# A change to a kernel

A Trainium2 kernel in raw Bass. Each change is traced through the code before it is run; then its result is given, and at the end why.

## The inputs

From the reference program:

~~~python
kernel_name = 'mk_gnn_preln_d2_gnn_r32_a3cde5'
~~~

The reference program's inputs, by name, type and shape:

~~~text
x: float32 [3125, 128]
src: int32 [100000]
dst: int32 [100000]
edge_weight: float32 [100000]
L0_gnn_ln1_g: float32 [128]
L0_gnn_ln1_b: float32 [128]
L0_gnn_W_head: float32 [128, 128]
L0_gnn_W_tail: float32 [128, 128]
L0_gnn_W_ent: float32 [128, 128]
L0_gnn_attn: float32 [1, 8, 16]
L0_gnn_ln2_g: float32 [128]
L0_gnn_ln2_b: float32 [128]
L0_gnn_W_ff1: float32 [512, 128]
L0_gnn_b_ff1: float32 [512]
L0_gnn_W_ff2: float32 [128, 512]
L0_gnn_b_ff2: float32 [128]
L1_gnn_W0: float32 [128, 128]
L1_gnn_b0: float32 [128]
L1_gnn_W1: float32 [128, 128]
L1_gnn_b1: float32 [128]
L1_gnn_W2: float32 [128, 128]
L1_gnn_b2: float32 [128]
~~~

## The kernel

This version passes the check below. Parts that the changes do not touch are left out, as marked.

~~~python
from contextlib import ExitStack
import concourse.bass as bass
from concourse import mybir
F32 = mybir.dt.float32
BF16 = mybir.dt.bfloat16
I32 = mybir.dt.int32
ALU = mybir.AluOpType
ACT = mybir.ActivationFunctionType
AX = mybir.AxisListType
P = 128
N_NODES = 3125
N_EDGES = 100000
F = 128
BN = 125
NB = N_NODES // BN
HEADS, HD = 8, 16
D_FF = 4 * F
FFC = D_FF // P
HOPS, ALPHA, SLOPE, EPS = 5, 0.15, 0.2, 1e-5
LAYERS = 3
TILES = -(-N_EDGES // P)
CHUNKS = 16
ITEM_COUNT = N_EDGES // P + NB
G = 4
SLOTS = 4
PER_ITER = G * SLOTS
ITEMS = -(-ITEM_COUNT // PER_ITER) * PER_ITER
ITERS = ITEMS // PER_ITER
GROUPS = ITERS * SLOTS
# ... lines 30 to 32 left out
KB = -(-ITEMS // P)
BANK = 512
BPB = BANK // F
BANKS = -(-NB // BPB)
BIG = 1e30
EVEN = BN // 16 * 16
EVEN_TILES = TILES // 16 * 16
PAD_ITEMS = ITEMS - ITEM_COUNT
FULL_ITERS = ITERS - PAD_ITEMS
# ... lines 42 to 44 left out
WN = 5
# ... lines 46 to 48 left out
BG = 4
BSLOTS = SLOTS // 2
BUILD_HOPS = HOPS - 1
KW = -(-WIN_ITEM_COUNT // P)
WIN_ITEMS = KW * P
BUILD_ITERS = WIN_ITEMS // (BUILD_HOPS * BSLOTS * BG)
CELL = NB * WN
# ... lines 56 to 58 left out
RING = 5
# ... lines 60 to 66 left out
PROJ = [(q // 2 * BANKS + q % 2 * BPB, min(NB, q // 2 * BANKS + (BPB if q % 2 == 0 else BANKS))) for q in range(7)]
assert PROJ[0][0] == 0 and PROJ[-1][1] == NB and all(p[1] == q[0] for p, q in zip(PROJ, PROJ[1:])) and 2 * BPB - 1 == BANKS
SCANS = 4
EXP_PARTS = 3
RADIX_BITS = 6
RADIX = 1 << RADIX_BITS
# ... lines 73 to 79 stand in the diff
    return k * BPB, min(NB, (k + 1) * BPB)
PARTS = ((0, (BANKS + 1) // 2), ((BANKS + 1) // 2, BANKS))
def part_buckets(part):
    return part[0] * BPB, min(NB, part[1] * BPB)
def gnn_stack(nc, a, out):
    ctx = ExitStack()
    with ctx:
        def sb(name, shape, dt=F32):
            return ctx.enter_context(nc.sbuf_tensor(name, shape, dt))
        def sem(name):
            return ctx.enter_context(nc.semaphore(name))
        def dram(name, shape, dt=F32):
            return nc.dram_tensor(name, shape, dt, kind="Internal").ap()
        tab_he = dram("tab_he", (P * NB, 2 * F))
        edge_fe = dram("edge_fe", (P, ITEMS, F))
        tab_f = dram("tab_f", (P * NB, F))
        FIELDS = ("src", "dst", "edge_weight")
        srt = dram("sorted", (TILES, len(FIELDS), P), I32)
        plain = [dram("sorted_" + n, (TILES, P), I32) for n in FIELDS]
        packed = [dram(f"packed{k}", (TILES * P, 4)) for k in range(SORT_PASSES)]
# ... lines 100 to 105 stand in the diff
        ps = ctx.enter_context(nc.psum_tensor("ps", [P, 8 * BANK], F32))
        def bank(k, n=BANK):
            return ps[:, k * BANK:k * BANK + n]
# ... lines 109 to 114 left out
        ex_it = sb("ex_it", [P, ITEMS, HEADS])
# ... lines 116 to 122 left out
        zeros = sb("zeros", [1, BANK], BF16)
# ... lines 124 to 150 left out
        item_b = sb("item_b", [P, KB], I32)
        ge = sb("ge", [P, KB, NB])
        grp_i = sb("grp_i", [P, 2, GB * G], I32)
        grp_f = sb("grp_f", [P, 2, GB * G])
        grp_hot = sb("grp_hot", [P, GB * G, NB])
        ends = sb("ends", [P, 4])
# ... lines 157 to 162 stand in the diff
        assert L == ITEMS * HEADS
        KEY_MAIN = L - P
# ... lines 165 to 172 left out
        x_sb, na, nb_pad = node
        nb_ = nb_pad[:, 0:NB]
        turned_flat = part(NB * BN)
        hT = turned_flat
        hot_t = turned_flat[0:BN, 0:2 * G * P].rearrange("p (s g e) -> p s g e", s=2, g=G)
# ... lines 178 to 183 stand in the diff
        hot_b = hot_flat[:, 0:SLOTS * G * BN // 2].bitcast(BF16).rearrange("p (s f g) -> p s f g", s=SLOTS, g=G)
        iota_g = hT[:, 0:BN * G // 2].bitcast(BF16).rearrange("p (f g) -> p f g", g=G)
        dloc_b = hT[:, BN * G // 2:BN * G // 2 + KB * P // 2].bitcast(BF16)
        item_deg = ex_it[:].rearrange("p i h -> p (i h)")[:, 0:GB * BN * G].rearrange("p (k n g) -> p k n g", k=GB, g=G)
        dst_all = ga_flat[:, 0:TILES].bitcast(I32)
# ... lines 189 to 192 left out
        row_i = [row_all[:, :, n * P:(n + 1) * P] for n in range(2)]
        row_w = U[:, 0:3 * KB * P].rearrange("p (k n) -> p k n", k=KB)[:, :, 2 * P:3 * P]
        row_f = [ga_flat[:, TILES + k * KB * P:TILES + (k + 1) * KB * P].rearrange("p (k e) -> p k e", e=P) for k in range(3)]
        row_b = nb_.rearrange("p b f -> p (b f)")[:, 0:KB * P].rearrange("p (k e) -> p k e", e=P)
# ... lines 197 to 239 left out
        ex_flat = ex_it[:].rearrange("p i h -> p (i h)")
        ring = [ex_flat[:, 0:wide], ex_flat[:, wide:2 * wide], fe_a[:].rearrange("p b f -> p (b f)")[:, 0:wide],
                x_sb.rearrange("p b f -> p (b f)")[:, 0:wide], ga_flat[:, 0:wide]]
        def cells_of(u):
# ... lines 244 to 249 stand in the diff
        win_rows_in = sem("win_rows_in")
        win_rows_ready = sem("win_rows_ready")
# ... lines 252 to 260 left out
        acc_ready = sem("acc_ready")
        acc_out = [sem(f"acc_out{u}") for u in range(BSLOTS)]
# ... lines 263 to 277 left out
        masks_set = sem("masks_set")
# ... lines 279 to 283 left out
        rows_ready = sem("rows_ready")
# ... lines 285 to 321 left out
        got = [sem(f"got{k}") for k in range(SLOTS)]
        got_first = [sem(f"got_first{k}") for k in range(SLOTS)]
        got_second = [sem(f"got_second{k}") for k in range(SLOTS)]
# ... lines 325 to 329 left out
        sums_out = sem("sums_out")
        gcn_done = sem("gcn_done")
        msgs_ready = sem("msgs_ready")
        groups_done = sem("groups_done")
# ... lines 334 to 361 left out
        x_again = sem("x_again")
        x_used = sem("x_used")
        y_out = sem("y_out")
        def staged_before(s):
            return GROUPS + AHEAD + (s - 1) * GROUPS
        def got_at(s, r, k, r0):
            each = G if s == 0 else G - 2
# ... lines 369 to 380 stand in the diff
            return GROUPS + 1 + 2 * s * GROUPS
        def item_of(r, k, ahead=0):
            return r * PER_ITER + (k + ahead) * G
        def win_item(s, r, u, j=0):
            return r * (BSLOTS * BG) + ((s - 1) * BUILD_ITERS * BSLOTS * BG + u * BG + j)
        def steps_before(s):
            return (s - 1) * BUILD_ITERS * BSLOTS
# ... lines 388 to 402 left out
        def nodes_of(table):
            return table.rearrange("(b p) f -> p b f", p=BN)
# ... lines 405 to 409 left out
        def _(sp):
# ... lines 411 to 435 left out
            sp.sem_inc(edges_sorted, 1)
# ... lines 437 to 441 left out
            sp.wait_ge(rows_ready, 2)
            steps = P // CHUNKS
# ... lines 444 to 453 stand in the diff
                    sp.dma_start(win_d.rearrange("(k p) -> p k", p=P), win_f[:, 0, :],
# ... lines 455 to 459 left out
                with sp.Fori(r0, r1) as r:
                    for k in range(SLOTS):
# ... lines 462 to 467 stand in the diff
            with sp.Fori(0, ITERS) as r:
                for k in range(SLOTS):
                    sp.wait_ge(groups_done, r * SLOTS + (k + 1))
                    sp.dma_start(ga[:, k], edge_fe[:, bass.ds(item_of(r, k), G), :]).then_inc(loaded[k], 16)
            for u in range(BSLOTS):
                sp.sem_inc(acc_out[u], 16 * BG)
            sp.wait_ge(targets_ready, 1)
            for n in range(HOPS):
                if n:
                    with sp.Fori(0, BUILD_ITERS) as r:
                        for u in range(BSLOTS):
                            _, to = nc.values_load_multi_w_load_instructions(
                                target[0:1, bass.ds(win_item(n, r, u), BG)], engines=(sp.engine,), min_val=0,
                                max_val=WINDOWS + WIN_SPARE - 1, skip_runtime_bounds_check_because=WHY_WINDOWS)
                            sp.wait_ge(acc_ready, r * BSLOTS + (steps_before(n) + u + 2))
# ... lines 483 to 485 left out
                if n < HOPS - 1:
                    b0, b1 = part_buckets(PARTS[0])
                    sp.wait_ge(sums_out, n * BANKS + PARTS[0][1])
                    sp.dma_start(rows_of(tab_f)[:, b0:b1], na[:, b0:b1]).then_inc(table_out, 16)
            for u in range(BSLOTS):
                sp.wait_ge(acc_out[u], 16 * BG * (BUILD_HOPS * BUILD_ITERS + 1))
# ... lines 492 to 499 left out
            for u in range(RING):
# ... lines 501 to 504 left out
                if u == 4:
                    sp.wait_ge(ff2_done, BANKS)
# ... lines 507 to 518 left out
            for k in range(BANKS):
                b0, b1 = bank_buckets(k)
                sp.wait_ge(next_out, (LAYERS - 1) * NB + b1)
                sp.dma_start(nodes_of(out)[:, b0:b1], na[0:BN, b0:b1]).then_inc(y_out, 16)
            sp.wait_ge(y_out, 16 * BANKS)
            sp.wait_ge(table_out, 16 * (2 + TABLES * len(PARTS)))
        @block.gpsimd
        def _(pool):
            pool.memset(ident[:], 0.0).then_inc(masks_set, 1)
            pool.wait_ge(masks_set, 1)
            pool.affine_select(out=ident[:], in_=ident[:], compare_op=ALU.not_equal, fill=1.0, base=0,
                               pattern=[[-1, P]], channel_multiplier=1).then_inc(masks_set, 1)
            pool.iota(iota_p[:], pattern=[[1, P]], base=0, channel_multiplier=0,
                      allow_small_or_imprecise_dtypes=True).then_inc(masks_set, 1)
            pool.iota(item_t[:], pattern=[[P, KB]], base=0, channel_multiplier=1).then_inc(masks_set, 1)
            pool.iota(thr[:, 0, :], pattern=[[1, NB + 1]], base=1, channel_multiplier=0,
# ... lines 535 to 540 stand in the diff
                      base=G * (P - 1), channel_multiplier=-G).then_inc(masks_set, 1)
            pool.memset(slide[:], 0.0).then_inc(masks_set, 1)
            pool.wait_ge(masks_set, MASKS)
# ... lines 544 to 548 left out
            with pool.If(pool.value_load(disorder[0:1, 0:1], min_val=0, max_val=TILES * P) != 0):
# ... lines 550 to 553 left out
                pool.affine_select(out=s_lower, in_=s_lower, compare_op=ALU.is_gt, fill=0.0, base=0,
                                   pattern=[[1, P]], channel_multiplier=-1).then_inc(sort_masks, 1)
                for n in range(SORT_PASSES):
                    with pool.Fori(0, TILES) as r:
                        pool.wait_ge(sort_ranked, r + (n * TILES + 1))
                        pool.sem_inc(sort_begun, 1)
# ... lines 560 to 565 left out
            for k in range(KB):
                pool.indirect_dma_start(row_all[:, k, :], None, tiles,
                                        bass.IndirectOffsetOnAxis(ap=item_t[:, k:k + 1], axis=0)).then_inc(rows_in, 16)
            def gather_pass(before, table, to, r0=0, r1=ITERS):
                with pool.Fori(r0, r1) as r:
# ... lines 571 to 577 stand in the diff
                                bass.IndirectOffsetOnAxis(ap=stage[:, k, j:j + 1], axis=0)).then_inc(landed[k], 16)
            pool.wait_ge(table_out, 2 * 16)
            gather_pass(0, tab_he, ga_wide, 0, WIN_GATHER_AT)
            pool.wait_ge(win_known, 1)
            for k in range(KW):
                pool.indirect_dma_start(win_all[:, k, :].bitcast(I32), None, tiles,
                                        bass.IndirectOffsetOnAxis(ap=win_t[:, k:k + 1], axis=0)).then_inc(win_rows_in, 16)
# ... lines 585 to 603 left out
            chain(g.tensor_tensor(of_steps[1], of_steps[0], spares, ALU.subtract))
            chain(g.tensor_tensor(wrow[0:1, :-1], win_same[0:1, 1:], wtmp[:, :-1], ALU.mult))
            chain(g.tensor_copy(wrow[0:1, WIN_ITEMS - 1:], wtmp[:, WIN_ITEMS - 1:]))
            chain(g.tensor_tensor(wtmp, wtmp, wrow[0:1], ALU.subtract))
            chain(g.tensor_tensor(of_steps[1], of_steps[1], spares, ALU.add))
# ... lines 609 to 616 stand in the diff
                c0, c1 = part_buckets(part)
                act.wait_ge(var_ready, n)
                nc.scalar.activation(stat[0:BN, 2, c0:c1], stat[0:BN, 1, c0:c1], ACT.Sqrt).then_inc(std_ready, 1)
            def turn_out(n, part):
                for k in range(*part):
                    b0, b1 = bank_buckets(k)
                    act.wait_ge(turned, n * BANKS + k + 1)
                    nc.scalar.copy(hT[:, b0 * BN:b1 * BN], bank(k, (b1 - b0) * BN)).then_inc(turned_out, 1)
            def stage_group(r, k, ahead=0):
                to = (k + ahead) % SLOTS
                nc.scalar.copy(stage[:, to, :], src_it[:, bass.ds(item_of(r, k, ahead), G)]).then_inc(staged, 1)
            def stage_pass(s):
                with act.Fori(0, ITERS) as r:
# ... lines 630 to 635 stand in the diff
            loads += [(ff1_raw[:], a["L0_gnn_W_ff1"].rearrange("(c p) f -> p c f", p=P)),
                      (ff2_raw[:], a["L0_gnn_W_ff2"]),
# ... lines 638 to 645 left out
            for to, of in loads:
                act.dma_start(to, of, allow_slow_non_contiguous=True).then_inc(consts_in, 16)
            std(1)
            for n, part_ in enumerate(PARTS):
                std(2 + n, part_)
                turn_out(0, part_)
                if n == 0:
# ... lines 653 to 658 stand in the diff
                    nc.scalar.copy(to[0:BN, b0:b1, :], proj_view(q, col)).then_inc(proj_out, 1)
            act.wait_ge(src_ready, 1)
# ... lines 661 to 663 left out
            nc.scalar.copy(item_deg.rearrange("p k n g -> p k (n g)"), ps[:, 0:GB * BANK].rearrange(
# ... lines 665 to 681 left out
            for r0, r1 in cut(WIN_TURN_AT, *range(KEY_LOAD_AT, KEY_LOAD_AT + 5), ITERS):
                if r0 == KEY_LOAD_AT:
                    act.wait_ge(key_out, 16 * (P // CHUNKS))
                    act.wait_ge(win_out, 64)
                if KEY_LOAD_AT <= r0 < KEY_LOAD_AT + 4:
                    for c in range((r0 - KEY_LOAD_AT) * KEY_PER_ITER, (r0 - KEY_LOAD_AT + 1) * KEY_PER_ITER):
                        own = item_key_d[c].rearrange("r e -> (r e)")
                        act.dma_start(key[c * HEADS:(c + 1) * HEADS, :],
                                      own[0:KEY_MAIN].partition_broadcast(HEADS)).then_inc(key_in, 16)
                        act.dma_start(key_last[c * HEADS:(c + 1) * HEADS, :],
                                      own[KEY_MAIN:L].partition_broadcast(HEADS)).then_inc(key_in, 16)
# ... lines 693 to 695 left out
            for n in range(-(-CI // BPB)):
                j0, j1 = n * BPB, min(CI, (n + 1) * BPB)
                act.wait_ge(score_turned, n + 1)
                nc.scalar.copy(e_sc[:, j0 * P:j1 * P], bank(n % BANKS, (j1 - j0) * P)).then_inc(score_out, 1)
# ... lines 700 to 708 left out
            for n in range(EXP_PARTS):
                act.wait_ge(shifted, EXP_PARTS + n + 1)
# ... lines 711 to 718 stand in the diff
            for s in range(1, HOPS):
# ... lines 720 to 729 stand in the diff
            for part_ in PARTS:
                if part_[0]:
                    turn_out(1, part_)
                for q in range(*part_):
                    b0, b1 = bank_buckets(q)
                    n = (b1 - b0) * BN
# ... lines 736 to 752 left out
        def _(pe):
            def clear(banks):
                for k in banks:
                    nc.tensor.matmul(bank(k), zeros[:, 0:P], zeros[:], start=True, stop=False, skip_group_check=True)
# ... lines 757 to 769 stand in the diff
                            mm.then_inc(cell_sums, 1)
                        buckets = buckets_of(pe, item_of(r, k))
                        pe.wait_ge(msgs_ready, r * (2 * SLOTS) + (msgs_before(s) + 2 * (k + 1)))
                        for j, b in enumerate(buckets):
                            if s == 1:
                                nc.tensor.matmul(ps[0:BN, bass.ds(b + W_SUMS, 1)], hot[:, k, j, :],
                                                 w_it[:, bass.ds(r * PER_ITER + (k * G + j), 1)],
                                                 start=False, stop=False, skip_group_check=True)
                            mm = nc.tensor.matmul(ps[0:BN, bass.ds(b * F, F)], hot[:, k, j, :], ga[:, k, j, :],
                                                  start=False, stop=False, skip_group_check=True)
                        mm.then_inc(groups_done, 1)
            def turn(n, rows_, part):
                pe.wait_ge(h_ready, len(PARTS) * n + PARTS.index(part) + 1)
                for k in range(*part):
                    b0, b1 = bank_buckets(k)
# ... lines 785 to 788 left out
            pe.sem_inc(groups_done, SLOTS)
            pe.sem_inc(hots_used, SLOTS)
            pe.wait_ge(masks_set, MASKS)
# ... lines 792 to 827 left out
            for q, (b0, b1) in enumerate(PROJ):
# ... lines 829 to 831 left out
                for b in range(b0, b1):
                    mm = nc.tensor.matmul(bank(q % 2 * BPB + b - b0, 3 * F)[0:BN], hT[:, b * BN:(b + 1) * BN], w_qkv[:],
# ... lines 834 to 849 left out
            for k in range(GB * G):
                mm = nc.tensor.matmul(small[0:BN, 0:NB], item_deg[:, k // G, :, k % G], grp_hot[:, k, :],
# ... lines 852 to 855 left out
            def score_groups(r0, r1):
                with pe.Fori(r0, r1) as r:
                    for k in range(SLOTS):
# ... lines 859 to 865 left out
                        for j, b in enumerate(buckets):
                            mm = nc.tensor.matmul(bank(2 + k % 2)[:, j * F:(j + 1) * F], hot_t[:, k % 2, j, :],
# ... lines 868 to 919 left out
            for part_ in PARTS:
# ... lines 921 to 924 left out
                for q in range(*part_):
                    b0, b1 = bank_buckets(q)
# ... lines 927 to 935 left out
                    for b in range(b0, b1):
                        for c in range(FFC):
                            mm = nc.tensor.matmul(bank(4 + q % 2)[0:BN, (b - b0) * F:(b - b0 + 1) * F],
# ... lines 939 to 943 left out
            for k in range(BANKS):
                pe.wait_ge(turned_out, 2 * BANKS + k + 1)
                b0, b1 = bank_buckets(k)
                for b in range(b0, b1):
                    mm = nc.tensor.matmul(bank(k)[0:BN, (b - b0) * F:(b - b0 + 1) * F],
# ... lines 949 to 958 left out
            for n in range(LAYERS):
                rows_ = (nb_, na)[n % 2]
                if n:
                    pe.wait_ge(next_out, n * NB)
                with pe.Fori(0, NB // RING) as r:
                    for u in range(RING):
                        pe.wait_ge(loops_in, r * RING + (n * NB + u + 1))
                        cells = cells_of(u)
                        for b in range(NB):
                            mm = nc.tensor.matmul(bank(u, BN).rearrange("p (w d) -> p w d", d=WN), rows_[0:BN, b, :],
# ... lines 969 to 974 left out
        def _(dve):
            count = [0]
            def link(ins):
                count[0] += 1
                ins.then_inc(dve_link, 1)
                dve.wait_ge(dve_link, count[0])
# ... lines 981 to 983 left out
            def layernorm(to, x, scratch, n, part=(0, BANKS)):
                c0, c1 = part_buckets(part)
                to, x, scratch = (y[0:BN, c0:c1] for y in (to, x, scratch))
# ... lines 987 to 1000 left out
            def onehots(to, r, k, ahead=0):
                return v.tensor_tensor(to[:, (k + ahead) % SLOTS],
                                       dloc[:, bass.ds(item_of(r, k, ahead), G)].unsqueeze(2).to_broadcast([P, G, BN]),
                                       iota_bn.unsqueeze(1).to_broadcast([P, G, BN]), ALU.is_equal)
            def message_pass(s):
                if s == 0:
# ... lines 1007 to 1014 stand in the diff
                i = win_item(s, r, u)
                v.tensor_tensor(hot_p[:, u], win_p[:, bass.ds(i, BG)].unsqueeze(2).to_broadcast([P, BG, P]),
                                iota_p[:].unsqueeze(1).to_broadcast([P, BG, P]), ALU.is_equal)
                for j in range(BG):
                    i = win_item(s, r, u, j)
                    ins = v.tensor_scalar(prod[:, u, j, :], iota_bn, win_b[:, bass.ds(i, 1)], win_w[:, bass.ds(i, 1)],
                                          ALU.is_equal, ALU.mult)
                ins.then_inc(prod_ready, 1)
            def build_sums(s, r, u):
                dve.wait_ge(cell_sums, r * BSLOTS + (steps_before(s) + u + 1))
                dve.wait_ge(acc_out[u], r * (16 * BG) + 16 * BG * ((s - 1) * BUILD_ITERS + 1))
                for j in range(BG):
                    before = win_acc[:, u, j - 1, 0:CELL] if j else win_acc[:, (u - 1) % BSLOTS, BG - 1, 0:CELL]
                    ins = v.scalar_tensor_tensor(
                        out=win_acc[:, u, j, 0:CELL], in0=before,
                        scalar=win_same[:, bass.ds(win_item(s, r, u, j), 1)],
                        in1=ps[:, 7 * BANK + j * CELL:7 * BANK + (j + 1) * CELL], op0=ALU.mult, op1=ALU.add)
                    if j < BG - 1:
                        ins.then_inc(sum_link, 1)
# ... lines 1034 to 1067 stand in the diff
                    sort_count[0] += 1
                    ins.then_inc(sort_link, 1)
# ... lines 1070 to 1076 left out
                for n in range(SORT_PASSES):
# ... lines 1078 to 1086 left out
                    dve.sem_inc(sort_counted, 1)
                    dve.wait_ge(sort_summed, n + 1)
                    chain(v.tensor_copy(s_base, bank(0, RADIX)))
                    steps, before = [0], sort_count[0]
                    STEPS = 8 + 4 * (n == 0)
                    with dve.Fori(0, TILES) as r:
                        def step(ins):
                            steps[0] += 1
                            ins.then_inc(sort_link, 1)
                            dve.wait_ge(sort_link, r * STEPS + (before + steps[0]))
                        v.tensor_tensor(s_hot, s_iota, s_digit[:, bass.ds(r, 1)].to_broadcast([P, RADIX]),
                                        ALU.is_equal).then_inc(sort_hot, 1)
# ... lines 1099 to 1118 left out
                        dve.sem_inc(sort_ranked, 1)
# ... lines 1120 to 1126 left out
                dve.sem_inc(sort_split, 1)
            dve.sem_inc(scores_done, SLOTS)
            v.memset(zeros[:], 0.0).then_inc(zeros_set, 1)
            v.memset(ones[:], 1.0).then_inc(zeros_set, 1)
            v.memset(nb_pad[:, NB, :], 0.0).then_inc(zeros_set, 1)
# ... lines 1132 to 1137 stand in the diff
            for b in range(NB):
                link(v.tensor_scalar(nb_.rearrange("p b f -> p (b f)")[:, 0:TILES], dst_allf, float(BN * (b + 1)),
                                     0.0, ALU.is_lt, ALU.add, accum_out=thr[:, 1, b:b + 1]))
            dve.sem_inc(counted, 1)
# ... lines 1142 to 1163 left out
            v.tensor_scalar(item_t[:], item_f[:, 2, :], float(TILES - 1), None, ALU.min).then_inc(tiles_known, 1)
# ... lines 1165 to 1184 left out
            for n, part_ in enumerate(PARTS):
# ... lines 1186 to 1188 left out
                v.tensor_tensor(na[0:BN, c0:c1], na[0:BN, c0:c1], over_nodes(B1, c1 - c0), ALU.add).then_inc(h_ready, 1)
                if n == 0:
                    dve.wait_ge(rows_in, KB * 16)
                    v.tensor_tensor(row_f[2], row_i[1], item_f[:, 3, :].unsqueeze(2).to_broadcast([P, KB, P]),
                                    ALU.subtract).then_inc(rows_ready, 1)
                    v.scalar_tensor_tensor(out=row_f[1], in0=row_i[1], scalar=float(KEY), op0=ALU.mult,
                                           in1=item_f[:, 1, :].unsqueeze(2).to_broadcast([P, KB, P]),
                                           op1=ALU.add).then_inc(rows_ready, 1)
                    link(v.tensor_copy(row_f[0], row_i[0]))
                    link(v.tensor_scalar(row_b, row_f[0], -(BN - 1) / 2, 1.0 / BN, ALU.add, ALU.mult))
                    link(v.tensor_scalar(row_b, row_b, ROUND, None, ALU.add))
# ... lines 1200 to 1207 stand in the diff
                dve.wait_ge(proj_out, 2 * (q + 1))
                v.tensor_copy(nb_[0:BN, b0:b1, :], proj_view(q, 1)).then_inc(tails_out, 1)
                v.tensor_scalar(fe_a[0:BN, b0:b1, :], proj_view(q, 2), ALPHA, None,
# ... lines 1211 to 1213 left out
            dve.wait_ge(key_out, 16 * (P // CHUNKS))
            dve.sem_inc(table_ready, 1)
            link(v.tensor_copy(iota_g, iota_bn.unsqueeze(2).to_broadcast([P, BN, G])))
            link(v.tensor_copy(dloc_b, dloc[:]))
            with dve.Fori(0, ITERS) as r:
                for k in range(SLOTS):
                    dve.wait_ge(hots_used, r * SLOTS + (k + 1))
                    v.tensor_tensor(hot_b[:, k], dloc_b[:, bass.ds(item_of(r, k), G)].unsqueeze(1).to_broadcast([P, BN, G]),
                                    iota_g, ALU.is_equal).then_inc(hots_ready, 1)
# ... lines 1223 to 1230 left out
            onehots(hot, 0, 0).then_inc(msgs_ready, 1)
            def reduce_scores(r, k):
                dve.wait_ge(step_link, r * (3 * SLOTS) + (3 * k + 3))
# ... lines 1234 to 1243 stand in the diff
                        v.tensor_tensor(heads, heads, bank(2 + k % 2).rearrange("p (g f) -> p g f", g=G),
                                        ALU.mult).then_inc(step_link, 1)
# ... lines 1246 to 1248 left out
                        v.scalar_tensor_tensor(out=heads, in0=heads, scalar=SLOPE, in1=heads, op0=ALU.mult,
                                               op1=ALU.max).then_inc(step_link, 1)
# ... lines 1251 to 1256 stand in the diff
            dve.wait_ge(table_out, 32)
            by_window = ends_at.rearrange("p (b j) -> p b j", j=WPB)
            run_deg, before_deg = stat[0:BN, 0, :], stat[0:BN, 1, :]
            link(v.tensor_tensor_scan(run_deg, ones[0:BN, 0:NB], deg_n[0:BN], 0.0, ALU.mult, ALU.add))
            tt(before_deg, run_deg, deg_n[0:BN], ALU.subtract)
# ... lines 1262 to 1280 left out
            v.tensor_scalar(win_t[:], win_it[:], float(TILES - 1), None, ALU.min).then_inc(win_known, 1)
# ... lines 1282 to 1314 left out
            def scan_carried(n, to, gaps, data, last, back, summing=False):
# ... lines 1316 to 1324 left out
                gates, new, run, cut = (carry[0:1, k, :].rearrange("o (h c) -> o h c", h=HEADS) for k in range(4))
# ... lines 1326 to 1355 left out
            dve.sem_inc(sums_known, 1)
            for n, part_ in enumerate(parts):
                dve.wait_ge(sum_logs_ready, n + 1)
                v.tensor_tensor(e_sc[:, part_], e_sc[:, part_], bw[:, part_], ALU.subtract).then_inc(shifted, 1)
            for n in range(-(-CI // BPB)):
                j0, j1 = n * BPB, min(CI, (n + 1) * BPB)
                dve.wait_ge(exp_turned, n + 1)
                v.tensor_copy(ex_it[:, j0 * CHUNKS:j1 * CHUNKS, :].rearrange("p i h -> p (i h)"),
                              bank(n % BANKS, (j1 - j0) * P)).then_inc(exp_out, 1)
            dve.wait_ge(exp_out, -(-CI // BPB))
            dve.sem_inc(acc_ready, 1)
            for n in range(HOPS):
# ... lines 1368 to 1379 left out
                for k in range(BANKS):
                    b0, b1 = bank_buckets(k)
# ... lines 1382 to 1387 stand in the diff
                if n == HOPS - 2:
                    dve.wait_ge(std_ready, 4)
                    link(v.reciprocal(dinv[0:BN], dinv[0:BN]))
                    v.tensor_tensor(dinv[0:BN], dinv[0:BN], w_deg[0:BN], ALU.mult).then_inc(dinv_ready, 1)
            dve.sem_inc(hops_done, 1)
            tt(na[0:BN], na[0:BN], h0[0:BN], ALU.add)
            dve.wait_ge(x_again, 32)
# ... lines 1395 to 1401 left out
            dve.sem_inc(x_used, 1)
            for q in range(BANKS):
                b0, b1 = bank_buckets(q)
# ... lines 1405 to 1408 left out
            dve.wait_ge(ff2_out, BANKS)
            for n, part_ in enumerate(PARTS):
                c0, c1 = part_buckets(part_)
                layernorm(na, h0, nb_, 7 + n, part_)
                v.tensor_scalar(na[0:BN, c0:c1], na[0:BN, c0:c1], 0.0, None, ALU.max).then_inc(h_ready, 1)
            for k in range(BANKS):
                b0, b1 = bank_buckets(k)
# ... lines 1416 to 1430 left out
            def next_rows(n, r, u):
                dve.wait_ge(next_done, r * RING + (n * NB + u + 1))
                to = (na, nb_)[n % 2][0:BN, bass.ds(r * RING + u, 1), :].rearrange("p b f -> p (b f)")
# ... lines 1434 to 1468 left out
~~~

## The check

Each version is built for the chip and then run in the instruction-level simulator with its race detector on. The run must end, and the outputs must be finite and agree with the reference within bounds. A version can fail by a data race, a semaphore race, a deadlock, NaN or inf, wrong values, a read of memory that it has not written, or a refusal by the build. The simulator fills memory that was never written with NaN and refuses most reads of bytes that still belong to an earlier tile. The race detector takes semaphore waits and drains, with what follows from them, as order. Queue order serves between TensorE's matmuls and transposes, except in the row-tile case below; on another engine it does not order a compute instruction's write after an earlier compute instruction's read, whatever the distance. It also counts as data races, when nothing orders them, two engines on one PSUM bank and 32-partition quadrant, reads included; two matmuls from different row tiles of one tiling mode into one bank and quadrant; and two Pool instructions in which different Q7 cores both read or both write the same 16 partitions, the cores being counted from each operand's start partition. A wait on an engine's compute instruction covers its earlier compute instructions. Most reads of SBUF or PSUM bytes last written under another tensor's name are refused, padding included.

## Change 1, to the kernel above

~~~diff
--- before.py
+++ after.py
@@ -73,7 +73,12 @@
 SORT_PASSES = 2
 assert N_NODES + BN < RADIX ** SORT_PASSES
 W_SUMS = (NB + 1) * F
-MASKS = 9
+MASKS = 10
+ON_PE = 2
+PE_CHUNK = CHUNKS - ON_PE
+SPLIT = 3
+KEY_BASE = 0x3000
+REP = 4
 assert PER_ITER == CHUNKS and ITEMS % CHUNKS == 0 and CHUNKS * HEADS == P and NB * BN == N_NODES
 assert W_SUMS + NB + 1 <= BANKS * BANK and BANKS < 8
 def bank_buckets(k):
@@ -100,6 +105,8 @@
         item_bucket_d = dram("item_bucket_d", (KB * P,), I32)
         item_key_d = dram("item_key_d", (CHUNKS, KB * P // CHUNKS, P))
         adj = dram("adj", (P, WINDOWS + WIN_SPARE, ROW))
+        item_src_d = dram("item_src_d", (KB * P // CHUNKS, ON_PE, P), BF16)
+        picks_d = dram("picks_d", (ITERS, ON_PE, P, NB * P), BF16)
         win_d = dram("win_d", (WIN_ITEMS,))
         cols_d = dram("cols_d", (P, 3 * WIN_ITEMS))
         dinv_d = dram("dinv_d", (N_NODES,))
@@ -157,6 +164,12 @@
         rows = sb("rows", [1, 4, HEADS, CHUNKS])
         carry = sb("carry", [1, 5, HEADS * CHUNKS])
         carry_col = sb("carry_col", [P, 4])
+        picks = sb("picks", [P, ON_PE, NB, P], BF16)
+        src_row = sb("src_row", [P, ON_PE, P], BF16)
+        node_key = sb("node_key", [P, NB, REP], BF16)
+        node_key_i = picks[:, 1].rearrange("p b e -> p (b e)")[:, 0:2 * NB * REP].bitcast(I32)
+        src_key = picks[:, 0].rearrange("p b e -> p (b e)")[:, 0:KB * P].rearrange("p (k e) -> p k e", e=P)
+        split_high = sb("split_high", [P, NB - 16, SPLIT, F], BF16)
         U = sb("U", [P, 3 * L])
         gap = sb("gap", [P, L + 2], BF16)
         e_sc, fw, bw = (U[:, k * L:(k + 1) * L] for k in range(3))
@@ -178,6 +191,9 @@
         ga_flat = part(SLOTS * G * 2 * F)
         ga_wide = ga_flat.rearrange("p (s g f) -> p s g f", s=SLOTS, g=G)
         ga = ga_flat.rearrange("p (s n) -> p s n", s=SLOTS)[:, :, 0:G * F].rearrange("p s (g f) -> p s g f", g=G)
+        rest = ga_flat.rearrange("p (s n) -> p s n", s=SLOTS)[:, :, G * F:2 * G * F]
+        split_low = x_sb.rearrange("p b f -> p (b f)")[:, 0:16 * SPLIT * F // 2].bitcast(BF16).rearrange(
+            "p (b n f) -> p b n f", n=SPLIT, f=F)
         ffa = ga_flat[:, 0:FFC * BPB * BN].rearrange("p (c n) -> p c n", c=FFC)
         hot_flat = part(SLOTS * G * BN)
         hot = hot_flat.rearrange("p (s g f) -> p s g f", s=SLOTS, g=G)
@@ -244,6 +260,23 @@
             return ring[u][0:BN].rearrange("p (w n) -> p w n", n=ROW)[:, :, 0:CELL].rearrange(
                 "p w (b d) -> p w b d", b=NB)
         turned_q = hot_flat[:, 0:RING * BN].rearrange("p (u n) -> p u n", n=BN)
+        def split_of(b0, b1):
+            return split_low[:, b0:b1] if b1 <= 16 else split_high[:, b0 - 16:b1 - 16]
+        def rest_of(k):
+            b0, b1 = bank_buckets(k)
+            return rest[0:BN, k % SLOTS, 0:(b1 - b0) * F].rearrange("p (b f) -> p b f", f=F)
+        src_keys = sem("src_keys")
+        srcs_out = sem("srcs_out")
+        src_row_in = [sem(f"src_row_in{t}") for t in range(ON_PE)]
+        picks_made = [sem(f"picks_made{t}") for t in range(ON_PE)]
+        picks_out = [sem(f"picks_out{t}") for t in range(ON_PE)]
+        picks_in = [sem(f"picks_in{t}") for t in range(ON_PE)]
+        high_ready = sem("high_ready")
+        rest_ready = sem("rest_ready")
+        mid_ready = sem("mid_ready")
+        split_ready = sem("split_ready")
+        rows_gathered = sem("rows_gathered")
+        rows_used = sem("rows_used")
         win_counted = sem("win_counted")
         win_summed = sem("win_summed")
         win_known = sem("win_known")
@@ -369,12 +402,14 @@
             before = 0 if s == 0 else G * ITERS + (G - 2) * ITERS * (s - 1)
             if k < SLOTS - 1:
                 return r * (16 * each) + 16 * (before + each)
-            skipped = PAD_ITEMS * s
+            assert s == 0
             if r0 < FULL_ITERS:
-                return r * (16 * each) + 16 * (before + each - skipped)
-            return r * (16 * (each - 1)) + 16 * (before - skipped + FULL_ITERS + each - 1)
+                return r * (16 * each) + 16 * each
+            return r * (16 * (each - 1)) + 16 * (FULL_ITERS + each - 1)
         def led_at(s, r):
             return r * 16 + 16 * (ITERS * (s - 1) + 1)
+        def picked_before(s):
+            return (s - 1) * ITERS
         def cut(*at):
             return list(zip(at[:-1], at[1:]))
         def msgs_before(s):
@@ -444,10 +479,22 @@
             for n in range(steps):
                 sp.dma_start(item_key_d.rearrange("c (k n) e -> n c k e", n=steps)[n],
                              row_f[1][n * CHUNKS:(n + 1) * CHUNKS]).then_inc(key_out, 16)
+            sp.wait_ge(src_keys, 1)
+            for n in range(steps):
+                sp.dma_start(item_src_d.rearrange("(k n) c e -> n c k e", n=steps)[n],
+                             src_key[n * CHUNKS + PE_CHUNK:(n + 1) * CHUNKS]).then_inc(srcs_out, 16)
             sp.sem_inc(stored[SLOTS - 1], 16)
+            for t in range(ON_PE):
+                sp.sem_inc(picks_out[t], 16)
             sp.wait_ge(table_ready, 1)
             sp.dma_start(rows_of(tab_he[:, 0:F]), na).then_inc(table_out, 16)
             sp.dma_start(rows_of(tab_he[:, F:2 * F]), x_sb).then_inc(table_out, 16)
+            def load_src_row(r, t):
+                sp.dma_start(src_row[:, t, :], item_src_d[bass.ds(r, 1), t, :].rearrange(
+                    "o e -> (o e)").partition_broadcast(P)).then_inc(src_row_in[t], 16)
+            sp.wait_ge(srcs_out, 16 * steps)
+            for t in range(ON_PE):
+                load_src_row(0, t)
             for r0, r1 in cut(0, WIN_OUT_AT, FULL_ITERS, ITERS):
                 if r0 == WIN_OUT_AT:
                     sp.wait_ge(win_known, 1)
@@ -462,6 +509,12 @@
                         sp.wait_ge(got[k], got_at(0, r, k, r0))
                         sp.dma_start(edge_fe[:, bass.ds(item_of(r, k), G), :],
                                      ga_wide[:, k, :, F:2 * F]).then_inc(stored[k], 16)
+                        if k % 2:
+                            t = k // 2
+                            sp.wait_ge(picks_made[t], r + 1)
+                            sp.dma_start(picks_d[bass.ds(r, 1), t].rearrange("o p n -> (o p) n"),
+                                         picks[:, t].rearrange("p b e -> p (b e)")).then_inc(picks_out[t], 16)
+                            load_src_row(r + 1, t)
             sp.wait_ge(shares_ready, EXP_PARTS)
             for k in range(SLOTS):
                 sp.wait_ge(stored[k], 16 * (ITERS + (k == SLOTS - 1)))
@@ -535,6 +588,7 @@
                       allow_small_or_imprecise_dtypes=True).then_inc(masks_set, 1)
             pool.iota(step5[:], pattern=[[WN, WPB]], base=WN - 1, channel_multiplier=-1,
                       allow_small_or_imprecise_dtypes=True).then_inc(masks_set, 1)
+            pool.iota(node_key_i, pattern=[[BN, NB], [0, REP]], base=KEY_BASE, channel_multiplier=1).then_inc(masks_set, 1)
             pool.iota(win_it[:], pattern=[[P, KW]], base=0, channel_multiplier=1,
                       allow_small_or_imprecise_dtypes=True).then_inc(masks_set, 1)
             pool.iota(grp_i[:, 0, :].rearrange("p (k g) -> p k g", g=G), pattern=[[G * P, GB], [1, G]],
@@ -571,7 +625,11 @@
                     for k in range(SLOTS):
                         pool.wait_ge(staged, r * SLOTS + (before + k + 1))
                         pool.sem_inc(begun, 1)
-                        for j in range(G - (k == SLOTS - 1 and r0 >= FULL_ITERS)):
+                        if table is tab_he:
+                            here = G - (k == SLOTS - 1 and r0 >= FULL_ITERS)
+                        else:
+                            here = G - (k == SLOTS - 1) * ON_PE
+                        for j in range(here):
                             landed = got if table is tab_he else (got_first, got_second, got, got)[j]
                             pool.indirect_dma_start(
                                 to[:, k, j, :], None, table,
@@ -609,8 +667,7 @@
             g.tensor_copy(target[:], wtmp).then_inc(targets_ready, 1)
             for s in range(1, HOPS):
                 pool.wait_ge(table_out, 16 * (2 + s * len(PARTS)))
-                for r0, r1 in cut(0, FULL_ITERS, ITERS):
-                    gather_pass(staged_before(s), tab_f, ga, r0, r1)
+                gather_pass(staged_before(s), tab_f, ga)
         @block.scalar
         def _(act):
             def std(n, part=(0, BANKS)):
@@ -630,6 +687,20 @@
                     for k in range(SLOTS):
                         act.wait_ge(groups_done, r * SLOTS + (s * GROUPS + k + 1))
                         stage_group(r, k)
+                        if k % 2 == 0:
+                            t = k // 2
+                            act.dma_start(picks[:, t].rearrange("p b e -> p (b e)"),
+                                          picks_d[bass.ds(r, 1), t].rearrange("o p n -> (o p) n")
+                                          ).then_inc(picks_in[t], 16)
+            def split_table(n):
+                for k in range(BANKS):
+                    b0, b1 = bank_buckets(k)
+                    act.wait_ge(sums_out, n * BANKS + k + 1)
+                    nc.scalar.copy(split_of(b0, b1)[0:BN, :, 0, :], na[0:BN, b0:b1]).then_inc(high_ready, 1)
+                for k in range(BANKS):
+                    b0, b1 = bank_buckets(k)
+                    act.wait_ge(rest_ready, n * BANKS + k + 1)
+                    nc.scalar.copy(split_of(b0, b1)[0:BN, :, 1, :], rest_of(k)).then_inc(mid_ready, 1)
             for p0, p1 in ((0, EVEN), (EVEN, BN)):
                 act.dma_start(h0[p0:p1], nodes_of(a["x"])[p0:p1]).then_inc(x_in, 16)
             loads = [(w_raw[:, k, :], a[n]) for k, n in enumerate(("L0_gnn_W_head", "L0_gnn_W_tail", "L0_gnn_W_ent"))]
@@ -653,6 +724,7 @@
                     for v, to in enumerate((dloc, w_it)):
                         act.wait_ge(rows_turned, v + 1)
                         nc.scalar.copy(to[:], turned_rows(v)).then_inc(items_ready, 1)
+            act.wait_ge(srcs_out, 16 * (P // CHUNKS))
             for q, (b0, b1) in enumerate(PROJ):
                 act.wait_ge(proj_done, q + 1)
                 for col, to in ((0, na), (2, x_sb)):
@@ -711,8 +783,6 @@
                 nc.scalar.activation(e_sc[:, n * w:(n + 1) * w], e_sc[:, n * w:(n + 1) * w],
                                      ACT.Exp).then_inc(shares_ready, 1)
             act.wait_ge(exp_out, -(-CI // BPB))
-            for p0, p1 in ((0, EVEN), (EVEN, BN)):
-                act.dma_start(x_sb[p0:p1], nodes_of(a["x"])[p0:p1]).then_inc(x_again, 16)
             act.wait_ge(win_out, 64)
             act.dma_start(wrow, win_d.partition_broadcast(P)).then_inc(wrow_in, 16)
             act.dma_start(U[:, cols_at:cols_at + 3 * WIN_ITEMS], cols_d).then_inc(cols_in, 16)
@@ -720,10 +790,16 @@
                 b0, b1 = part_buckets(PARTS[1])
                 act.wait_ge(sums_out, s * BANKS)
                 act.dma_start(rows_of(tab_f)[:, b0:b1], na[:, b0:b1]).then_inc(table_out, 16)
+                split_table(s - 1)
+                for t in range(ON_PE):
+                    act.wait_ge(picks_out[t], 16 * (ITERS + 1))
                 stage_pass(s)
                 if s == 1:
                     act.wait_ge(var_ready, 4)
                     nc.scalar.activation(dinv[0:BN], dinv[0:BN], ACT.Sqrt).then_inc(std_ready, 1)
+            act.wait_ge(groups_done, SLOTS + HOPS * GROUPS)
+            for p0, p1 in ((0, EVEN), (EVEN, BN)):
+                act.dma_start(x_sb[p0:p1], nodes_of(a["x"])[p0:p1]).then_inc(x_again, 16)
             std(5, PARTS[0])
             turn_out(1, PARTS[0])
             std(6, PARTS[1])
@@ -757,13 +833,32 @@
             def sum_pass(s):
                 for r0, r1 in ((0, BUILD_ITERS), (BUILD_ITERS, ITERS)) if s else ((0, ITERS),):
                     sum_groups(s, r0, r1, s > 0 and r0 == 0)
+            def gather_rows(s, r, t, building):
+                if building:
+                    pe.wait_ge(acc_ready, r * BSLOTS + (steps_before(s) + t + 1))
+                else:
+                    pe.wait_ge(rows_used, r * ON_PE + (picked_before(s) * ON_PE + t))
+                pe.wait_ge(picks_in[t], r * 16 + 16 * (picked_before(s) + 1))
+                to = bank(7, F)
+                nc.tensor.matmul(to, zeros[:, 0:P], zeros[:, 0:F], start=True, stop=False, skip_group_check=True)
+                for b in range(NB):
+                    mm = nc.tensor.matmul(to.unsqueeze(1).to_broadcast([P, SPLIT, F]), picks[0:BN, t, b, :],
+                                          split_of(b, b + 1)[0:BN].rearrange("p b n f -> p (b n) f"),
+                                          start=False, stop=False, skip_group_check=True)
+                mm.then_inc(rows_gathered, 1)
             def sum_groups(s, r0, r1, building):
+                if s and r0 == 0:
+                    pe.wait_ge(split_ready, s * BANKS)
+                if s and not building:
+                    pe.wait_ge(acc_ready, steps_before(s + 1) + 1)
                 with pe.Fori(r0, r1) as r:
                     for k in range(SLOTS):
-                        if building and k % 2 == 0:
+                        if s and k % 2 == 0:
+                            gather_rows(s, r, k // 2, building)
+                        if building and k % 2:
                             u = k // 2
                             pe.wait_ge(prod_ready, r * BSLOTS + (steps_before(s) + u + 1))
-                            pe.wait_ge(acc_ready, r * BSLOTS + (steps_before(s) + u + 1))
+                            pe.wait_ge(rows_used, r * ON_PE + (picked_before(s) * ON_PE + u + 1))
                             for j in range(BG):
                                 mm = nc.tensor.matmul(ps[:, 7 * BANK + j * CELL:7 * BANK + (j + 1) * CELL],
                                                       hot_p[:, u, j, :], prod[:, u, j, :], start=True, stop=True)
@@ -1007,8 +1102,7 @@
                     first_hop()
                 else:
                     onehots(hot, 0, 0).then_inc(msgs_ready, 1)
-                    build_factors(s, 0, 0)
-                    for r0, r1 in cut(0, FULL_ITERS, BUILD_ITERS - 1, BUILD_ITERS, ITERS - 1, ITERS):
+                    for r0, r1 in cut(0, BUILD_ITERS, ITERS - 1, ITERS):
                         message_groups(s, r0, r1)
                 dve.wait_ge(groups_done, SLOTS + (s + 1) * GROUPS)
             def build_factors(s, r, u):
@@ -1034,34 +1128,65 @@
                         dve.wait_ge(sum_link, r * (BSLOTS * (BG - 1)) + ((steps_before(s) + u) * (BG - 1) + j + 1))
                 ins.then_inc(acc_ready, 1)
                 dve.wait_ge(acc_ready, r * BSLOTS + (steps_before(s) + u + 2))
-            def weigh(r, k):
-                rows_ = ga[:, k].rearrange("p g (h d) -> p (g h) d", h=HEADS)
-                by = ex_it[:, bass.ds(item_of(r, k), G), :].rearrange("p g h -> p (g h)").unsqueeze(2).to_broadcast(
-                    [P, G * HEADS, HD])
-                v.tensor_tensor(rows_, rows_, by, ALU.mult).then_inc(msgs_ready, 1)
+            def weigh(r, k, n=G):
+                rows_ = ga[:, k, 0:n].rearrange("p g (h d) -> p (g h) d", h=HEADS)
+                by = ex_it[:, bass.ds(item_of(r, k), n), :].rearrange("p g h -> p (g h)").unsqueeze(2).to_broadcast(
+                    [P, n * HEADS, HD])
+                return v.tensor_tensor(rows_, rows_, by, ALU.mult)
+            def weigh_gathered(s, r, t):
+                dve.wait_ge(rows_gathered, r * ON_PE + (picked_before(s) * ON_PE + t + 1))
+                by = ex_it[:, bass.ds(r * PER_ITER + (PE_CHUNK + t), 1), :].rearrange("p g h -> p (g h)").unsqueeze(
+                    2).to_broadcast([P, HEADS, HD])
+                v.tensor_tensor(ga[:, SLOTS - 1, G - ON_PE + t].rearrange("p (h d) -> p h d", h=HEADS),
+                                bank(7, F).rearrange("p (h d) -> p h d", h=HEADS), by, ALU.mult).then_inc(rows_used, 1)
             def first_hop():
                 with dve.Fori(0, ITERS) as r:
                     for k in range(SLOTS):
                         dve.wait_ge(loaded[k], r * 16 + 16)
                         onehots(hot, r, k).then_inc(msgs_ready, 1)
-                        weigh(r, k)
+                        weigh(r, k).then_inc(msgs_ready, 1)
             def message_groups(s, r0, r1):
                 with dve.Fori(r0, r1) as r:
                     for k in range(SLOTS):
                         dve.wait_ge(got_first[k], led_at(s, r))
                         dve.wait_ge(got_second[k], led_at(s, r))
-                        dve.wait_ge(got[k], got_at(s, r, k, r0))
-                        weigh(r, k)
-                        if k < SLOTS - 1 or r1 < ITERS:
-                            r_, k_ = (r, k + 1) if k < SLOTS - 1 else (r + 1, 0)
+                        if k < SLOTS - 1:
+                            dve.wait_ge(got[k], got_at(s, r, k, r0))
+                            weigh(r, k).then_inc(msgs_ready, 1)
+                        else:
+                            weigh(r, k, G - ON_PE).then_inc(msgs_ready, 1)
+                        more = k < SLOTS - 1 or r1 < ITERS
+                        r_, k_ = (r, k + 1) if k < SLOTS - 1 else (r + 1, 0)
+                        if more:
                             dve.wait_ge(groups_done, r * SLOTS + (s * GROUPS + k + 2))
                             dve.wait_ge(got_first[k_], led_at(s, r_))
                             onehots(hot, r, k, 1).then_inc(msgs_ready, 1)
-                        if r0 < BUILD_ITERS and k % 2 == 0:
+                        if k % 2 == 0:
+                            weigh_gathered(s, r, k // 2)
+                        if r0 < BUILD_ITERS and k % 2:
                             build_sums(s, r, k // 2)
-                        elif r0 < BUILD_ITERS and (k < SLOTS - 1 or r1 < BUILD_ITERS):
-                            dve.wait_ge(got_second[k_], led_at(s, r_))
-                            build_factors(s, r_, k_ // 2)
+                        elif r0 < BUILD_ITERS:
+                            if k == 0:
+                                dve.wait_ge(got_second[k_], led_at(s, r_))
+                            build_factors(s, r, k // 2)
+            def split_table(n):
+                def rests(k):
+                    b0, b1 = bank_buckets(k)
+                    dve.wait_ge(high_ready, n * BANKS + k + 1)
+                    if k >= SLOTS:
+                        dve.wait_ge(split_ready, n * BANKS + k - SLOTS + 1)
+                    v.tensor_tensor(rest_of(k), na[0:BN, b0:b1], split_of(b0, b1)[0:BN, :, 0, :],
+                                    ALU.subtract).then_inc(rest_ready, 1)
+                def lows(k):
+                    b0, b1 = bank_buckets(k)
+                    dve.wait_ge(mid_ready, n * BANKS + k + 1)
+                    v.tensor_tensor(split_of(b0, b1)[0:BN, :, 2, :], rest_of(k), split_of(b0, b1)[0:BN, :, 1, :],
+                                    ALU.subtract).then_inc(split_ready, 1)
+                for k in range(BANKS + 2):
+                    if k < BANKS:
+                        rests(k)
+                    if k >= 2:
+                        lows(k - 2)
             def sort_edges():
                 sort_count = [0]
                 def chain(ins):
@@ -1132,6 +1257,7 @@
             dve.wait_ge(masks_set, MASKS)
             dve.wait_ge(dst_in, 32)
             link(v.tensor_scalar(step5[:], step5[:], 0.0, None, ALU.is_ge))
+            link(v.tensor_copy(node_key[:].rearrange("p b q -> p (b q)"), node_key_i.bitcast(BF16)[:, 0:2 * NB * REP:2]))
             link(v.tensor_copy(dst_allf, dst_all))
             link(v.scalar_tensor_tensor(out=nb_.rearrange("p b f -> p (b f)")[:, 0:TILES], in0=dst_allf, scalar=0.0,
                                         in1=dst_next, op0=ALU.add, op1=ALU.is_gt, accum_out=thr[:, 1, NB:NB + 1]))
@@ -1200,8 +1326,12 @@
                     link(v.tensor_scalar(row_b, row_b, -ROUND, None, ALU.add))
                     link(v.scalar_tensor_tensor(out=row_f[0], in0=row_b, scalar=-float(BN), in1=row_f[0], op0=ALU.mult,
                                                 op1=ALU.add))
-                    v.scalar_tensor_tensor(out=row_f[0], in0=row_f[0], scalar=float(NB), in1=row_b, op0=ALU.mult,
-                                           op1=ALU.add).then_inc(rows_ready, 1)
+                    link(v.scalar_tensor_tensor(out=row_f[0], in0=row_f[0], scalar=float(NB), in1=row_b, op0=ALU.mult,
+                                                op1=ALU.add))
+                    dve.sem_inc(rows_ready, 1)
+                    link(v.tensor_scalar(row_b.bitcast(I32), row_i[0], float(KEY_BASE), None, ALU.add))
+                    link(v.tensor_copy(src_key, row_b.bitcast(BF16)[:, :, 0:2 * P:2]))
+                    dve.sem_inc(src_keys, 1)
             dve.wait_ge(rows_turned, 3)
             v.tensor_copy(src_it[:], turned_rows(2)).then_inc(src_ready, 1)
             for q, (b0, b1) in enumerate(PROJ):
@@ -1234,10 +1364,19 @@
                 v.tensor_reduce(ex_it[:, bass.ds(item_of(r, k), G), :],
                                 ga_wide[:, k % SLOTS, :, 0:F].rearrange("p g (h d) -> p g h d", h=HEADS),
                                 AX.X, ALU.add).then_inc(scores_done, 1)
+            def make_picks(r, t):
+                dve.wait_ge(src_row_in[t], r * 16 + 16)
+                dve.wait_ge(picks_out[t], r * 16 + 16)
+                by = [P, NB, P // REP, REP]
+                v.tensor_tensor(picks[:, t].rearrange("p b (m q) -> p b m q", q=REP),
+                                src_row[:, t].rearrange("p (m q) -> p m q", q=REP).unsqueeze(1).to_broadcast(by),
+                                node_key[:].unsqueeze(2).to_broadcast(by), ALU.is_equal).then_inc(picks_made[t], 1)
             def score_groups(r0, r1):
                 with dve.Fori(r0, r1) as r:
                     for k in range(SLOTS):
                         onehots(hot, r, k, 1).then_inc(msgs_ready, 1)
+                        if k % 2 == 0:
+                            make_picks(r, k // 2)
                         heads = ga_wide[:, k, :, 0:F]
                         dve.wait_ge(got[k], got_at(0, r, k, r0))
                         dve.wait_ge(tails_ready, r * SLOTS + (k + 1))
@@ -1251,6 +1390,7 @@
                         dve.wait_ge(step_link, r * (3 * SLOTS) + (3 * k + 2))
                         v.tensor_tensor(heads, heads, attn_ps.unsqueeze(1).to_broadcast([P, G, F]),
                                         ALU.mult).then_inc(step_link, 1)
+            dve.wait_ge(srcs_out, 16 * (P // CHUNKS))
             score_groups(0, 1)
             score_groups(1, WIN_COUNT_AT)
             ends_at, ends_i, junk = win_tmp
@@ -1382,6 +1522,8 @@
                     v.tensor_tensor(na[0:BN, b0:b1], bank(k, (b1 - b0) * F)[0:BN].rearrange("p (b f) -> p b f", f=F),
                                     fe_a[0:BN, b0:b1], ALU.add).then_inc(sums_out, 1)
                 dve.wait_ge(sums_out, (n + 1) * BANKS)
+                if n < HOPS - 1:
+                    split_table(n)
                 if n == 1:
                     link(v.tensor_scalar(w_deg[0:BN], stat[0:BN, 0, :], 0.0, None, ALU.is_gt))
                     v.tensor_scalar(dinv[0:BN], stat[0:BN, 0, :], 1e-30, None, ALU.max).then_inc(var_ready, 1)
~~~

### Trace

1. The diff, in order.
- Constants: `MASKS` 9 to 10; `ON_PE`=2, `PE_CHUNK`=14, `SPLIT`, `KEY_BASE`, `REP`.
- DRAM: `item_src_d`, `picks_d`.
- SBUF: `picks` (12800 B), `src_row` (512), `node_key` (200), `split_high` (6912); views `rest`, `split_low`, `src_key`, `node_key_i`.
- Twelve semaphore names; `got_at` keeps `k == SLOTS - 1` for hop 0 only.
- SP stores source keys, loads `src_row`, stores `picks`.
- Pool: one iota; slot 3 gathers two items in hops 1 to 4.
- ACT: reloads `picks`, `split_table`, reload of `x_sb` moved later.
- PE: `gather_rows` into bank 7; cells move to odd k.
- DVE: keys, `make_picks`, `weigh_gathered`, `split_table`, reordered build.

2. Sizes. 781+25=806 items, so ITEMS=816, ITERS=51, GROUPS=204, PAD_ITEMS=10, FULL_ITERS=41, KB=7, BANKS=7. `item_src_d` has 896/16=56 rows. The last `load_src_row(r + 1, t)` reads row 51. Row k*8+n gets partitions n*16+14 and +15 of column k, which is item 16(8k+n)+14+t. All 56 rows are written, so row 51 is in bounds and holds data. SBUF grows by about 20 KB; the total cannot be formed from the printed lines.

3. Do the keys stay distinct? The iota gives 12288+125b+p and the row gives 12288+src, at most 15412 for a node. These integers are exact in fp32. Their low halves, 0x3000 to 0x3C37, are positive normal bf16 patterns, so equality of patterns is equality of nodes. Partitions 125 to 127 repeat a neighbour bucket, but PE reads `picks[0:BN, ...]`. `row_b` is rewritten only after the `link` on the last `row_f[0]`.

4. Scratch in `picks`. `node_key_i` is in half 1, made by Pool and read after `dve.wait_ge(masks_set, MASKS)`; ten increments match the one added iota. `src_key` is in half 0, read by SP's stores; `dve.wait_ge(srcs_out, 16 * (P // CHUNKS))` precedes `make_picks`, and 8 stores give 128. ACT's added wait on `srcs_out` depends on SP and on DVE's part 0, neither of which needs ACT's projections. No cycle.

5. The pick loop. r=0,t=0: `src_row_in` 16 and `picks_out` 16 (from `sem_inc`) let DVE write; `picks_made`=1; SP stores and loads row 1. r=1 waits for 32 on both. The new row load is after `picks_made`, hence after DVE's read. At r=50 the store brings `picks_out` to 16*52, which is ACT's `16 * (ITERS + 1)`. Each semaphore's next increment follows the previous wait.
Could SP's wait at odd k starve DVE? DVE makes t=0 at k=0 and t=1 at k=2, before SP needs them.
The operands reduce to at most three free dimensions (`node_key`: 25, 32 with step 0, 4); `tensor_reduce` here already uses three, and the Trainium skill states three 3-D patterns for this layout.

6. Gather counts. For k<3, j=0 and 1 go to `got_first` and `got_second`, j=2 and 3 to `got`: 204+102(s-1)+2 per slot at r=0, matching `got_at`. Slot 3 has only the first two semaphores, and DVE does not wait on `got[3]` in these hops. Items 14 and 15 come from `weigh_gathered`, which indexes `r * PER_ITER + (PE_CHUNK + t)` and slot 3, rows 2 and 3. Consistent.

7. The split. DVE's `rests(4)` needs `split_ready` 1, that is `lows(0)`, issued at k=2. ACT does all highs, then mids, each on `rest_ready`. DVE's `lows` waits `mid_ready`. No cycle, and `rest` slot reuse is ordered after ACT's read. `split_low` takes 3072 of 3200 fp32 words; buckets 16 to 24 fit in `split_high`. Only rows 0:BN are written and read. The terms recover nearly 24 mantissa bits.
`rest` is the upper half of each slot, and gathers write the lower half. Its earlier reader, the `stored` DMA, is waited for by SP before `loaded`, which DVE awaited. Whether any omitted view lies in that half is not printed.

8. Moved reload of `x_sb`. Old readers of `x_sb` (tab_he store) finish before `dve.wait_ge(table_out, 32)`. The reload now follows `groups_done` ≥ 4+5*204, after every `gather_rows`. DVE still waits `x_again` 32 before use. ACT reaches it without needing DVE's later steps.

9. Bank 7 with building, r general, s=1. k=0: PE waits `acc_ready` ≥ 2r+1, meaning both builds of r-1 were read. DVE reads and raises `rows_used` to 2r+1. k=1: cells wait for that. k=2: gather waits `acc_ready` ≥ 2r+2, after build u=0. k=3: cells wait `rows_used` 2r+2. Alternation is strict, so PE and DVE never share the bank unordered. At r=BUILD_ITERS, `acc_ready` ≥ steps_before(s+1)+1 covers all builds, then `rows_used` alone serves. At the next hop's r=0, `split_ready` covers the last DVE read.

10. Deadlock inside a trip? DVE at k=0 weighs, makes the next one-hot, reads gather 0 (PE reached it after r-1), then makes factors 0. k=1: PE has prod 1 and `rows_used`, gives `cell_sums`; DVE builds. k=2: gather 1, factors 1. k=3: build 1. PE's group 3 needs `msgs_ready` 8r+8, raised by `weigh(r, 3)`, which follows both `weigh_gathered` on DVE, so that wait covers them. The last trip r=50 skips k=3's next one-hot. `hot_p` and `prod` reuse follows the previous `cell_sums` wait.

11. WAR on slot 3 rows 2,3: at k=0 the `groups_done` wait shows only group (r-1,1). The suspicion closes on `rows_gathered`: that matmul follows group (r-1,3) on PE, so the wait covers its reads. For `picks` reload, ACT's wait shows group (r-1,k) done, after `gather_rows(r-1,k//2)`. `picks_in` at r=0 of hop 1 is 16, as PE expects.

12. `to.unsqueeze(1).to_broadcast([P, SPLIT, F])` gives a PSUM output of 384 elements on 128 addresses. The zero matmul with `start=True` sets bits there, so each element should add where the bit is set. The three writes to one address are 128 columns apart. The Trainium skill states accumulation element by element but does not say what repeated addresses in one matmul do. The moving size 384 is within 512. This is the riskiest point for values.

13. Weighing: no ordering fault or count error was found. The riskiest new access is the shared bank 7, closed by `pe.wait_ge(rows_used, ...)` and `pe.wait_ge(acc_ready, ...)`. Left over are the step-0 accumulation, unseen overlays and space. The forecast is a pass.

Verdict before the run: it passes the check (chance of passing: 71 in 100).

### Result

The version was refused by the build.

~~~text
AssertionError: Matmult output 0 (ps): the access pattern [[4096, 128], [0, 3], [1, 128]] ([step, count] pairs, steps in elements) names some elements more than once. No semaphore wait can go between two writes of one instruction, and bass does not define which of them stays (an accumulating DMA loses additions). Name each element once, or split the instruction into several, each waiting for the one before to complete.
  line 1014, in _: sum_pass(n)
  line 835, in sum_pass: sum_groups(s, r0, r1, s > 0 and r0 == 0)
  line 857, in sum_groups: gather_rows(s, r, k // 2, building)
  line 845, in gather_rows: mm = nc.tensor.matmul(to.unsqueeze(1).to_broadcast([P, SPLIT, F]), picks[0:BN, t, b, :],
~~~

## Trying a fix

Step 12 names this output: `[0, 3]` is the `SPLIT` broadcast of `to`, so its 128 addresses are each named three times. The build requires distinct elements in an instruction's output pattern. Separate matmuls per split term, accumulating in TensorE queue order, supply that while keeping the sum.

~~~diff
--- before.py
+++ after.py
@@ -843,7 +843,7 @@
                 nc.tensor.matmul(to, zeros[:, 0:P], zeros[:, 0:F], start=True, stop=False, skip_group_check=True)
                 for b in range(NB):
-                    mm = nc.tensor.matmul(to.unsqueeze(1).to_broadcast([P, SPLIT, F]), picks[0:BN, t, b, :],
-                                          split_of(b, b + 1)[0:BN].rearrange("p b n f -> p (b n) f"),
-                                          start=False, stop=False, skip_group_check=True)
+                    for n in range(SPLIT):
+                        mm = nc.tensor.matmul(to, picks[0:BN, t, b, :], split_of(b, b + 1)[0:BN, 0, n, :],
+                                              start=False, stop=False, skip_group_check=True)
                 mm.then_inc(rows_gathered, 1)
             def sum_groups(s, r0, r1, building):
~~~

Each matmul now names 128 distinct columns, and the 75 of one gather add onto the cleared bank in TensorE order. The last still raises `rows_gathered` once, so no count or space total moves. The refusal came while the PE block was being traced, so the DVE block is untested: its four-dimensional `make_picks` operands, unseen overlays and races may still fail. The order recounted for bank 7 and slot 3 favours a pass. Chance of passing: 77 in 100.

The patched version deadlocked.

~~~text
DeadlockException: Deadlock detected!
simulate(): machine quiescent with 12 timeline(s) still parked — deadlock:
  Core 0: DVE waits for ACT, ACT waits for DVE.
  The program has branches, so an instruction said to be still to come may never run.
  Core 0: DVE is stuck at I-10606 (TensorTensor, kernel.py:1178): high_ready (Sem110) is 7 and must be >= 8. ACT I-2197 (TensorCopy, kernel.py:699) would add 1, but comes 2 instructions after I-2193, where ACT is stuck; 20 more instructions would add to it.
  Core 0: ACT is stuck at I-2193 (Activation, kernel.py:799): var_ready (Sem224) is 3 and must be >= 4. DVE I-10638 (TensorScalarPtr, kernel.py:1529) would add 1, but comes 18 instructions after I-10606, where DVE is stuck; 4 more instructions would add to it.
  Core 0: PE is stuck at I-5213 (RegisterMove, just after kernel.py:832): split_ready (Sem113) is 
~~~

### A second try, on top of the first

The first fault is gone: the build accepts the split matmuls, and a deadlock that the refusal hid now shows. At `n == 1` DVE calls `split_table(1)`, whose `rests(0)` needs `high_ready` 1*7+0+1 = 8; hop 0 left 7. ACT gives the eighth in its `split_table(s - 1)` at `s == 2`, but is still at the end of `s == 1`, at `act.wait_ge(var_ready, 4)`, with 3. The fourth comes from DVE's `dinv` instruction, which the change's inserted `split_table(n)` precedes. Step 7 checked only the split's own waits. The PE line is cut after `split_ready`; `sum_groups` waits there for the same split. `var_ready` has to come first, so the DVE call moves below that block. The other pair, `std_ready` 4 at `n == HOPS - 2`, is raised by ACT in `s == 1` and needs no move.

~~~diff
--- before.py
+++ after.py
@@ -1523,9 +1523,9 @@
                                     fe_a[0:BN, b0:b1], ALU.add).then_inc(sums_out, 1)
                 dve.wait_ge(sums_out, (n + 1) * BANKS)
-                if n < HOPS - 1:
-                    split_table(n)
                 if n == 1:
                     link(v.tensor_scalar(w_deg[0:BN], stat[0:BN, 0, :], 0.0, None, ALU.is_gt))
                     v.tensor_scalar(dinv[0:BN], stat[0:BN, 0, :], 1e-30, None, ALU.max).then_inc(var_ready, 1)
+                if n < HOPS - 1:
+                    split_table(n)
                 if n == HOPS - 2:
                     dve.wait_ge(std_ready, 4)
~~~

DVE now raises `var_ready` to 4 before it needs `high_ready` 8, so ACT takes the square root and enters its split for hop 2. Neither of the two moved-past instructions touches `na`, `rest` or the split tables by name, and no count or space changes. The run got through hop 1 without a reported race. Later hops repeat that pattern; the moved `x_sb` reload and the final values are still untested, which leaves a moderate risk. Chance of passing: 83 in 100.

The patched version passed the check.

The last run confirms both patches together: the check passes, though the patched version was not run on a chip. The first try's run had already shown that the build accepts the separate matmuls, and the passing run differs from it only by the move. Together the two patches cure both faults. They give up the single matmul over all three `SPLIT` terms, and at `n == 1` the start of `split_table` ahead of the `dinv` instructions.

## Why change 1 failed

Two rules decide. The build's message gives the first: an output pattern may name each element once, since no wait fits between two writes of one instruction. The kernel before the change broadcast only inputs in its printed lines. The second follows from in-order waiting: two engines stop when each waits for an increment that stands behind the other's wait. Before the change, no split stood between the sums and the `var_ready` block.

On a chip. The build refuses this version, so no program exists and nothing reaches a chip.

The trace in hindsight. Step 12 had the place and the right operand, but treated it as a matter of values, and step 13 forecast a pass with "step-0 accumulation" listed as left over. What went unchecked is whether a step-0 pattern is legal as an output. The printed code offers a contrast: the other `to_broadcast` operands shown are inputs, while the other printed matmul outputs name each element once. A question of legality ranks before any question of value, since the build comes first.

Step 12 also noted that the writes to one address are 128 columns apart; the rule has no term for distance.

Step 7's "No cycle" is false. It set the split's waits only against each other, and not against what surrounds the two calls of `split_table`: the `var_ready` block after it on DVE, and ACT's `act.wait_ge(var_ready, 4)` at the end of the pass before. Step 10 looked for a deadlock only inside a trip, so no step walked both queues across the passage from one hop to the next.

To carry over. When a change broadcasts or overlaps an instruction's output, expand its access pattern: the build refuses an output that names an element more than once, as a step of 0 with a count above 1 does, though an input may name one repeatedly. When a change inserts a handshake between two engines, walk both queues across the hop boundary too, with the older waits on either side of the new calls.
